# A change to a kernel

A Trainium2 kernel in Tile for eight cores. Each change is traced through the code before it is run; then its result is given, and at the end why.

## The reference

~~~python
import numpy as np
import jax
import jax.numpy as jnp
def _softmax(x, axis=-1):
    return jax.nn.softmax(x, axis=axis)
def _gelu(x):
    return jax.nn.gelu(x, approximate=True)
def _silu(x):
    return jax.nn.silu(x)
def _sigmoid(x):
    return jax.nn.sigmoid(x)
def _layernorm(x, axis=-1, eps=1e-05):
    m = jnp.mean(x, axis=axis, keepdims=True)
    v = jnp.var(x, axis=axis, keepdims=True)
    return (x - m) / jnp.sqrt(v + eps)
def _scatter_add(tgt, idx, src, axis=0):
    return tgt.at[idx].add(src)
def _segment_sum(src, seg, n):
    return jax.ops.segment_sum(src, seg, n)
kernel_name = 'mk_adj_ffn_d1_adj_r2_e0c368'
def setup_float32(seed: int=0):
    np.random.seed(seed)
    _w = jnp.asarray
    def _rec_inputs():
        import jax
        import jax.numpy as jnp
        _gk = jax.random.key(0)
        x = -0.0003929 + 0.9999 * jax.random.normal(jax.random.fold_in(_gk, 1), (128, 64, 128), jnp.float32)
        _w = (1.0 + jnp.arange(64, dtype=jnp.float32)) ** (-0.5)
        _w = _w / _w.mean()
        _pij = jnp.clip(0.0625 * _w[:, None] * _w[None, :], 0.0, 1.0)
        _a = jax.random.uniform(jax.random.fold_in(_gk, 2), (64, 64)) < _pij
        _a = jnp.logical_or(_a, jnp.swapaxes(_a, -1, -2))
        _a = jnp.logical_or(_a, jnp.eye(64, dtype=bool))
        _af = _a.astype(jnp.float32)
        _af = _af * jax.random.uniform(jax.random.fold_in(_gk, 3), (64, 64), jnp.float32, 0.05, 1)
        adj = _af
        return (x, adj)
    x, adj = _rec_inputs()
    def _L0_gnn_setup():
        import jax, jax.numpy as jnp
        import numpy as np
        EPS = 1e-05
        def _batchnorm(x, gamma, beta):
            mu = jnp.mean(x, axis=0)
            var = jnp.var(x, axis=0)
            return (x - mu) * jax.lax.rsqrt(var + EPS) * gamma + beta
        key = jax.random.key(0)
        ks = jax.random.split(key, 4)
        b, n, d, h, o = (32, 1024, 128, 256, 128)
        features = jax.random.normal(ks[0], (b, n, d), dtype=jnp.float32)
        A = jax.random.uniform(ks[1], (n, n), dtype=jnp.float32)
        lim1 = float(np.sqrt(6.0 / (d + h)))
        W1 = jax.random.uniform(ks[2], (h, d), minval=-lim1, maxval=lim1, dtype=jnp.float32)
        b1 = jnp.zeros((h,), jnp.float32)
        lim2 = float(np.sqrt(6.0 / (h + o)))
        W2 = jax.random.uniform(ks[3], (o, h), minval=-lim2, maxval=lim2, dtype=jnp.float32)
        b2 = jnp.zeros((o,), jnp.float32)
        g1 = jnp.ones((h,), jnp.float32)
        be1 = jnp.zeros((h,), jnp.float32)
        g2 = jnp.ones((o,), jnp.float32)
        be2 = jnp.zeros((o,), jnp.float32)
        return {'features': features, 'A': A, 'W1': W1, 'b1': b1, 'g1': g1, 'be1': be1, 'W2': W2, 'b2': b2, 'g2': g2, 'be2': be2}
    _L0_gnn_all = _L0_gnn_setup()
    _L0_gnn_in = {k: v for k, v in _L0_gnn_all.items() if k in ('W1', 'b1', 'g1', 'be1', 'W2', 'b2', 'g2', 'be2')}
    del _L0_gnn_all
    def _L0_ffn_setup():
        import jax, jax.numpy as jnp
        import numpy as np
        N_EXPERTS = 8
        TOP_K = 2
        key = jax.random.key(0)
        ks = jax.random.split(key, 5)
        B, T, C, E, H = (8, 1024, 128, 8, 341)
        scale = 1.0 / np.sqrt(C)
        return {'x': jax.random.normal(ks[0], (B, T, C), dtype=jnp.float32), 'router_w': jax.random.normal(ks[1], (E, C), dtype=jnp.float32) * scale, 'w1': jax.random.normal(ks[2], (E, H, C), dtype=jnp.float32) * scale, 'w2': jax.random.normal(ks[3], (E, C, H), dtype=jnp.float32) * (1.0 / np.sqrt(H)), 'w3': jax.random.normal(ks[4], (E, H, C), dtype=jnp.float32) * scale}
    _L0_ffn_all = _L0_ffn_setup()
    _L0_ffn_in = {k: v for k, v in _L0_ffn_all.items() if k in ('router_w', 'w1', 'w2', 'w3')}
    del _L0_ffn_all
    return {'x': x, 'adj': adj, 'L0_gnn_W1': _L0_gnn_in['W1'], 'L0_gnn_b1': _L0_gnn_in['b1'], 'L0_gnn_g1': _L0_gnn_in['g1'], 'L0_gnn_be1': _L0_gnn_in['be1'], 'L0_gnn_W2': _L0_gnn_in['W2'], 'L0_gnn_b2': _L0_gnn_in['b2'], 'L0_gnn_g2': _L0_gnn_in['g2'], 'L0_gnn_be2': _L0_gnn_in['be2'], 'L0_ffn_router_w': _L0_ffn_in['router_w'], 'L0_ffn_w1': _L0_ffn_in['w1'], 'L0_ffn_w2': _L0_ffn_in['w2'], 'L0_ffn_w3': _L0_ffn_in['w3']}
def reference_float32(x, adj, L0_gnn_W1, L0_gnn_b1, L0_gnn_g1, L0_gnn_be1, L0_gnn_W2, L0_gnn_b2, L0_gnn_g2, L0_gnn_be2, L0_ffn_router_w, L0_ffn_w1, L0_ffn_w2, L0_ffn_w3):
    import jax
    import jax.numpy as jnp
    def _L0_gnn_ref(features, A, W1, b1, g1, be1, W2, b2, g2, be2):
        import jax, jax.numpy as jnp
        import numpy as np
        EPS = 1e-05
        def _batchnorm(x, gamma, beta):
            mu = jnp.mean(x, axis=0)
            var = jnp.var(x, axis=0)
            return (x - mu) * jax.lax.rsqrt(var + EPS) * gamma + beta
        b, n, d = features.shape
        A_norm = A + jnp.eye(n, dtype=A.dtype)
        deg = jnp.sum(A_norm, axis=0) + jnp.sum(A_norm, axis=1) - jnp.diagonal(A_norm)
        dinv = jax.lax.rsqrt(deg)
        A_hat = A_norm * dinv[:, None] * dinv[None, :]
        agg = jnp.einsum('nm,bmd->bnd', A_hat, features)
        x = agg.reshape(-1, d)
        h = jax.nn.relu(_batchnorm(x @ W1.T + b1, g1, be1))
        out = h @ W2.T + b2
        out = _batchnorm(out, g2, be2)
        return out.reshape(b, n, -1)
    def _L0_ffn_ref(x, router_w, w1, w2, w3):
        import jax, jax.numpy as jnp
        import numpy as np
        N_EXPERTS = 8
        TOP_K = 2
        B, T, C = x.shape
        flat = x.reshape(-1, C)
        logits = flat @ router_w.T
        probs = jax.nn.softmax(logits, axis=-1)
        topk_probs, topk_idx = jax.lax.top_k(probs, TOP_K)
        topk_probs = topk_probs / (jnp.sum(topk_probs, axis=-1, keepdims=True) + 1e-09)
        onehot = jax.nn.one_hot(topk_idx, N_EXPERTS, dtype=flat.dtype)
        gates = jnp.einsum('nk,nke->ne', topk_probs, onehot)
        h1 = jnp.einsum('nc,ehc->neh', flat, w1)
        h3 = jnp.einsum('nc,ehc->neh', flat, w3)
        h = jax.nn.silu(h1) * h3
        y = jnp.einsum('neh,ech->nec', h, w2)
        out = jnp.einsum('ne,nec->nc', gates, y)
        return out.reshape(B, T, C)
    x = x + _L0_gnn_ref(_layernorm(x, axis=-1), adj, L0_gnn_W1, L0_gnn_b1, L0_gnn_g1, L0_gnn_be1, L0_gnn_W2, L0_gnn_b2, L0_gnn_g2, L0_gnn_be2)
    x = x + _L0_ffn_ref(_layernorm(x, axis=-1), L0_ffn_router_w, L0_ffn_w1, L0_ffn_w2, L0_ffn_w3)
    return x
_drawn_inputs = setup_float32
def setup_float32(seed=0):
    import zlib
    import numpy as np
    out = dict(_drawn_inputs(seed))
    spreads = {'L0_gnn_b1': (0.0, 0.1),
     'L0_gnn_g1': (1.0, 0.2),
     'L0_gnn_be1': (0.0, 0.1),
     'L0_gnn_b2': (0.0, 0.1),
     'L0_gnn_g2': (1.0, 0.2),
     'L0_gnn_be2': (0.0, 0.1)}
    factors = {}
    for name, (base, spread) in spreads.items():
        noise = np.random.default_rng([zlib.crc32(name.encode()), seed]).standard_normal(out[name].shape)
        drawn = base * np.exp(spread * noise) if base else spread * noise
        out[name] = jnp.asarray(drawn.astype(out[name].dtype))
    for name, factor in factors.items():
        out[name] = (out[name] * factor).astype(out[name].dtype)
    return out
def setup_inputs():
    return {k: jnp.asarray(v).astype(jnp.bfloat16) for k, v in setup_float32(0).items()}
def reference(**inputs):
    out = reference_float32(**{k: v.astype(jnp.float32) for k, v in inputs.items()})
    return jax.tree.map(lambda v: v.astype(jnp.bfloat16), out)
~~~

## The kernel

This version passes the check below.

~~~python
import concourse.bass as bass
import concourse.tile as tile
from concourse import mybir
from concourse.libnrt import PhysicalAddress, fabric_of
from concourse.replica_groups import get_dma_mask_from_physical, logical_to_physical_core_id
BF = mybir.dt.bfloat16
F32 = mybir.dt.float32
AF = mybir.ActivationFunctionType
ALU = mybir.AluOpType
AX = mybir.AxisListType
ET = mybir.EngineType
EPS = 1e-5
TOK = 1024
NT = 8
E, H, C = 8, 341, 128
T, Q = 11, 31
NG = 2
KP = 124
NCH = NG * T
HU = 114
CAP = 64
def input_shard_spec():
    return {"x": (("core_a", "core_b", "hbm"), None, None)}
def kernel(tc, ins, outs):
    nc = tc.nc
    with (
        tc.sbuf_pool(name="const", bufs=1) as cp,
        tc.sbuf_pool(name="act", bufs=4) as wp,
        tc.psum_pool(name="ps", bufs=1) as pp,
        tc.manual_schedule(engines={ET.PE, ET.Activation, ET.DVE, ET.Pool, ET.SP}),
    ):
        body(tc, nc, ins, outs[0], cp, wp, pp)
def body(tc, nc, ins, out, cp, wp, pp):
    V, S, G, PE = nc.vector, nc.scalar, nc.gpsimd, nc.tensor
    group = [list(range(8))]
    def sb(shape, dt, name, pool=cp, **kw):
        return pool.tile(shape, dt, name=name, **kw)
    def psum(name, tag, dt):
        return pp.tile([128, 512 if dt is F32 else 1024], dt, name=name, tag=tag, bufs={"g": 6, "w": 1, "d": 1}[tag])
    def psg(name, dt=F32):
        return psum(name, "g", dt)
    def psw(name, dt=F32):
        return psum(name, "w", dt)
    def psd(name, dt=F32):
        return psum(name, "d", dt)
    x_tok = sb([128, NT, C], BF, "x_tok")
    adj = sb([128, 64], BF, "adj")
    xr = ins["x"].rearrange("b n c -> (b n) c").rearrange("(t p) c -> p t c", p=128)
    w1n = sb([128, 2, 128], BF, "w1n")
    w2n = sb([128, 256], BF, "w2n")
    rwn = sb([8, 128], BF, "rwn")
    bn = sb([128, 6], BF, "bn")
    nat = {nm: sb([KP, NG, T * C], BF, nm + "nat") for nm in ("w1", "w3")}
    nat["w2"] = sb([C, E, H], BF, "w2nat")
    for t in (0, 2):
        nc.sync.dma_start(out=x_tok[:, t:t + 2, :], in_=xr[:, t:t + 2, :])
    nc.sync.dma_start(out=w1n[:], in_=ins["L0_gnn_W1"].rearrange("(j p) c -> p j c", p=128))
    for t in (4, 6):
        nc.sync.dma_start(out=x_tok[:, t:t + 2, :], in_=xr[:, t:t + 2, :])
    nc.sync.dma_start(out=w2n[:], in_=ins["L0_gnn_W2"][:, :])
    nc.sync.dma_start(out=rwn[:], in_=ins["L0_ffn_router_w"][:, :])
    for nm in ("w1", "w3"):
        nc.sync.dma_start(
            out=nat[nm][:],
            in_=ins["L0_ffn_" + nm].rearrange("e h c -> (e h c)").rearrange("(g p f) -> p g f", g=NG, p=KP))
    rank = nc.sync.partition_id()
    epsc = sb([128, 1], F32, "epsc")
    V.memset(epsc[:], EPS)
    warm = sb([128, 1], F32, "warm")
    S.activation(warm[:], epsc[:], AF.Sqrt)
    ones_f = sb([128, 128], F32, "ones_f")
    id_f = sb([128, 128], F32, "id_f")
    id2 = sb([64, 2, 64], F32, "id2")
    a64 = sb([64, 2, 64], F32, "a64")
    mhalf = sb([128, 4], F32, "mhalf")
    V.memset(mhalf[:], -0.5)
    G.memset(ones_f[:], 1.0)
    G.affine_select(out=id_f[:], in_=ones_f[:], compare_op=ALU.is_equal, fill=0.0, base=0,
                    pattern=[[-1, 128]], channel_multiplier=1)
    G.dma_start(out=adj[:], in_=ins["adj"][:, :].unsqueeze(0).to_broadcast([2, 64, 64]))
    G.dma_start(out=bn[:, 0:2], in_=ins["L0_gnn_g1"].rearrange("(j p) -> p j", p=128))
    G.dma_start(out=bn[:, 2:4], in_=ins["L0_gnn_be1"].rearrange("(j p) -> p j", p=128))
    jmat = sb([128, 1], BF, "jmat")
    V.memset(jmat[:], 1.0 / C)
    ident = sb([128, 128], BF, "ident")
    V.tensor_copy(ident[:], id_f[:])
    offd = sb([128, 64], BF, "offd")
    for pb in (slice(0, 64), slice(64, 128)):
        V.tensor_scalar(offd[pb, :], id_f[pb, pb], -1.0, 1.0, ALU.mult, ALU.add)
    cmat = sb([128, 128], BF, "cmat")
    V.tensor_scalar(cmat[:], id_f[:], -1.0 / C, None, ALU.add)
    def keep_warm(ps, n):
        for _ in range(n):
            PE.matmul(ps[:, 0:128], lhsT=ident[:], rhs=ident[:], start=True, stop=True)
    idle0 = psw("idle0")
    keep_warm(idle0, 13)
    twice = lambda m: m.unsqueeze(1).to_broadcast([64, 2, 64])
    flat = lambda m: m.rearrange("p a b -> p (a b)")
    V.tensor_copy(id2[:], twice(id_f[0:64, 0:64]))
    dg = psg("dg")
    st = sb([128, NT, 6], F32, "st")
    mv = sb([128, NT, 2], F32, "mv")
    rstd = sb([128, NT], F32, "rstd")
    xTn = sb([128, 2, 512], BF, "xTn")
    w1T = sb([128, 256], BF, "w1T_gnn")
    w1c = sb([128, 256], BF, "w1c")
    w2T = sb([128, 264], BF, "w2T_gnn")
    gs = sb([128, NT, 256], BF, "gs")
    junk = sb([128, 64], F32, "junk")
    rsum = sb([128, 1], F32, "rsum")
    dinv = sb([128, 1], F32, "dinv")
    ahs = sb([64, 3, 64], F32, "ahs")
    V.memset(ahs[:], 0.0)
    ahT = sb([128, 128], BF, "ahT")
    def ln_stats(t):
        V.bn_stats(st[:, t, :], x_tok[:, t, :])
    def ln_aggr(t):
        V.bn_aggr(mv[:, t, :], st[:, t, :])
    def ln_sqrt(hf):
        sl = slice(4 * hf, 4 * hf + 4)
        S.activation(rstd[:, sl], mv[:, sl, 1], AF.Sqrt, bias=epsc[:, 0:1], scale=1.0)
    def ln_rec(hf):
        sl = slice(4 * hf, 4 * hf + 4)
        V.reciprocal(rstd[:, sl], rstd[:, sl])
    xT_ps = [psd("xT_ps0", BF), psg("xT_ps1", BF)]
    def x_trans(ts):
        for t in ts:
            PE.transpose(xT_ps[t // 4][:, t % 4 * 128:(t % 4 + 1) * 128], x_tok[:, t, :], ident[:])
    g_ps = {}
    def lin1(t):
        if t % 2 == 0:
            g_ps[t] = psg(f"g{t}")
        g = g_ps[t // 2 * 2][:, (t % 2) * 256:(t % 2) * 256 + 256]
        g_ps[t, 0] = g
        PE.matmul(g, lhsT=xTn[:, t // 4, (t % 4) * 128:(t % 4 + 1) * 128], rhs=w1c[:], start=True, stop=True)
    def lin1_out(t, eng):
        if eng is S:
            S.activation(gs[:, t, :], g_ps[t, 0], AF.Identity, scale=rstd[:, t:t + 1])
        else:
            eng.tensor_scalar(gs[:, t, :], g_ps[t, 0], rstd[:, t:t + 1], None, ALU.mult)
    x_trans(range(4))
    keep_warm(idle0, 1)
    wt_ps = psg("wt_ps", BF)
    for j in range(2):
        PE.transpose(wt_ps[:, j * 128:(j + 1) * 128], w1n[:, j, :], ident[:])
    keep_warm(idle0, 2)
    x_trans(range(4, 6))
    S.copy(xTn[:, 0, :], xT_ps[0][:, 0:512])
    for t in range(4):
        ln_stats(t)
    G.tensor_tensor(a64[:], twice(adj[0:64, :]), id2[:], ALU.add)
    upto = sb([128, 128], BF, "upto")
    iot = sb([128, CAP, 8], BF, "iot")
    G.affine_select(out=upto[:], in_=ones_f[:], compare_op=ALU.is_ge, fill=0.0, base=0,
                    pattern=[[1, 128]], channel_multiplier=-1)
    G.iota(iot[:], pattern=[[1, CAP], [0, 8]], base=1, channel_multiplier=0, allow_small_or_imprecise_dtypes=True)
    for t in range(4):
        ln_aggr(t)
    ln_sqrt(0)
    V.scalar_tensor_tensor(junk[:], adj[:], 1.0, offd[:], ALU.mult, ALU.mult, accum_out=rsum[:])
    PE.matmul(dg[:, 0:1], lhsT=flat(a64[:]), rhs=ones_f[0:64, 0:1], start=True, stop=True)
    S.copy(w1T[:], wt_ps[:, 0:256])
    S.activation(dinv[:], dg[:, 0:1], AF.Sqrt, bias=rsum[:, 0:1], scale=1.0)
    ln_stats(4)
    ln_rec(0)
    for t in (5, 6):
        ln_stats(t)
    w1c_ps = psg("w1c_ps")
    PE.matmul(w1c_ps[:, 0:256], lhsT=cmat[:], rhs=w1T[:], start=True, stop=True)
    S.copy(w1c[:], w1c_ps[:, 0:256])
    x_trans(range(6, 8))
    keep_warm(psg("idle1"), 2)
    V.reciprocal(dinv[:], dinv[:])
    V.tensor_scalar(ahs[:, 1, :], a64[:, 0, :], dinv[0:64, 0:1], None, ALU.mult)
    ln_stats(7)
    for t in range(4, 8):
        ln_aggr(t)
    for t in range(4):
        lin1(t)
    ahT_ps = psw("ahT_ps")
    for b in range(2):
        PE.matmul(ahT_ps[:, 64 * b:64 * b + 64], lhsT=flat(ahs[:, 1 - b:3 - b, :]), rhs=id_f[0:64, 0:64],
                  start=True, stop=True)
    S.copy(xTn[:, 1, :], xT_ps[1][:, 0:512])
    lin1_out(0, S)
    lin1_out(1, S)
    lin1_out(2, V)
    lin1_out(3, V)
    ln_sqrt(1)
    S.activation(ahT[:], ahT_ps[:, 0:128], AF.Identity, scale=dinv[:, 0:1])
    S.dma_start(out=nat["w2"][:], in_=ins["L0_ffn_w2"].rearrange("e c h -> c e h"))
    ln_rec(1)
    for t in range(4, 8):
        lin1(t)
    for j in range(2):
        PE.transpose(wt_ps[:, 256 + j * 128:256 + (j + 1) * 128], w2n[:, j * 128:(j + 1) * 128], ident[:])
    PE.transpose(wt_ps[:, 512:520], rwn[:], ident[0:8, 0:8])
    for t in range(4, 8):
        lin1_out(t, V if t == 6 else S)
    S.copy(w2T[:], wt_ps[:, 256:520])
    h_ps = [[None, None], [None, None]]
    st1 = sb([128, 2, 2, 6], F32, "st1")
    for nh in range(2):
        for j in range(2):
            p = psg(f"h{j}{nh}")
            for t in range(4):
                PE.matmul(p[:, t * 128:(t + 1) * 128], lhsT=gs[:, 4 * nh + t, j * 128:(j + 1) * 128], rhs=ahT[:],
                          start=True, stop=True)
            V.bn_stats(st1[:, j, nh, :], p[:])
            h_ps[j][nh] = p
    G.dma_start(out=bn[:, 4:5], in_=ins["L0_gnn_g2"].rearrange("(j p) -> p j", p=128))
    G.dma_start(out=bn[:, 5:6], in_=ins["L0_gnn_be2"].rearrange("(j p) -> p j", p=128))
    xT = sb([128, 2, 512], BF, "xT")
    def reorder(eng, dst, src, **kw):
        d = dst.rearrange("c (a b p) -> c a p b", a=2, b=2)
        s = src.rearrange("c (a p b) -> c a p b", a=2, b=2)
        if kw:
            eng.activation(d, s, AF.Identity, **kw)
        else:
            eng.copy(d, s)
    wT = {nm: sb([128, E, 3 * HU], BF, nm + "T") for nm in ("w1", "w3")}
    w2p = sb([C, E, 3 * HU], BF, "w2p")
    w2x = sb([HU, 3 * E, C], BF, "w2x")
    for m in (wT["w1"], wT["w3"], w2p):
        G.memset(m[:, :, H:], 0.0)
    def wtrans(nm, j0):
        ps = {0: psg, 16: psd, 8: psw}[j0](f"tp{nm}{j0}", BF)
        n = min(8, NCH - j0)
        for i in range(n):
            g, t = divmod(j0 + i, T)
            PE.transpose(ps[:, i * KP:(i + 1) * KP], nat[nm][:, g, t * C:(t + 1) * C], ident[0:KP, 0:KP])
        def evac(eng):
            for g in range(NG):
                a, b = max(j0, g * T), min(j0 + n, g * T + T)
                if a < b:
                    d = wT[nm][:, 4 * g:4 * g + 4, (a - g * T) * Q:(b - g * T) * Q]
                    (S.copy if eng is S else V.tensor_copy)(
                        d.rearrange("c e (t q) -> c t e q", q=Q),
                        ps[:, (a - j0) * KP:(b - j0) * KP].rearrange("c (t e q) -> c t e q", e=4, q=Q))
        return evac
    def w2_perm(e0, e1):
        G.tensor_copy(w2p[:, e0:e1, 0:H].rearrange("c e (t q) -> c e t q", q=Q),
                      nat["w2"][:, e0:e1, :].rearrange("c e (q t) -> c e t q", t=T))
    def w2_trans(b, ps, a=0, z=8):
        for i in range(a, z):
            e, k = divmod(8 * b + i, 3)
            PE.transpose(ps[0:HU, i * C:(i + 1) * C], w2p[:, e, k * HU:(k + 1) * HU], ident[:])
        def evac(eng, a=0, z=8):
            (S.copy if eng is S else V.tensor_copy)(
                w2x[:, 8 * b + a:8 * b + z, :].rearrange("p a b -> p (a b)"), ps[0:HU, a * C:z * C])
        return evac
    def exchange(src, n, name):
        rcv = sb([128, 8, n], F32, name)
        with tc.collective(replica_groups=group, shared_outs=[rcv[:]], sems=1, stream=name) as cc:
            inc = cc.remote_dma_broadcast_einops(rcv[:], src, remote_sem=cc.sems[0], repeat="R p f -> S p R f")
            cc.wait_inc(cc.sems[0], inc, acquire=[rcv[:]])
        return rcv
    G.tensor_copy(xT[:, 0, :].rearrange("c (a b p) -> c a p b", a=2, b=2),
                  xTn[:, 0, :].rearrange("c (a p b) -> c a p b", a=2, b=2))
    reorder(S, xT[:, 1, :], xTn[:, 1, :])
    rwc_ps = psw("rwc_ps")
    PE.matmul(rwc_ps[:, 0:8], lhsT=cmat[:], rhs=w2T[:, 256:264], start=True, stop=True)
    rwf = sb([128, 16], F32, "rwf")
    rwb = sb([128, 2, 16], BF, "rwb")
    S.copy(rwf[:, 0:8], rwc_ps[:, 0:8])
    r1 = exchange(st1[:].rearrange("p a b c -> p (a b c)"), 24, "bn1")
    G.tensor_copy(rwf[:, 8:16:2], rwf[:, 1:8:2])
    G.tensor_copy(rwf[:, 9:16:2], rwf[:, 0:8:2])
    wtrans("w1", 0)(S)
    ev = wtrans("w1", 16)
    ev1 = wtrans("w1", 8)
    ev1(S)
    ev(V)
    ev3 = [wtrans("w3", 0), wtrans("w3", 16), wtrans("w3", 8)]
    keep_warm(psg("idle3"), 8)
    bnf = sb([128, 6], F32, "bnf")
    V.tensor_copy(bnf[:], bn[:])
    V.tensor_copy(rwb[:, 0, :], rwf[:])
    V.tensor_tensor(rwb[:, 1, :], rwf[:], rwb[:, 0, :], ALU.subtract)
    cmg = sb([128, 128], F32, "cmg")
    rwg = sb([128, 16], F32, "rwg")
    G.tensor_scalar(cmg[:], cmat[:], bnf[:, 4:5], 1.0, ALU.mult, ALU.mult)
    G.tensor_scalar(rwg[:], rwf[:], bnf[:, 4:5], 1.0, ALU.mult, ALU.mult)
    w2_perm(0, 1)
    mv1 = sb([128, 2, 2], F32, "mv1")
    sd1 = sb([128, 2], F32, "sd1")
    rs1 = sb([128, 2], F32, "rs1")
    gm1 = sb([128, 2], F32, "gm1")
    bi1 = sb([128, 2], F32, "bi1")
    nbe1 = sb([128, 1], F32, "nbe1")
    V.tensor_scalar(nbe1[:], bnf[:, 3:4], -1.0, None, ALU.mult)
    for j in range(2):
        V.bn_aggr(mv1[:, j, :], r1[:, :, 12 * j:12 * j + 12])
    S.activation(sd1[:], mv1[:, :, 1], AF.Sqrt, bias=epsc[:, 0:1], scale=1.0)
    V.tensor_tensor(gm1[:], mv1[:, :, 0], bnf[:, 0:2], ALU.mult)
    V.scalar_tensor_tensor(bi1[:, 0:1], sd1[:, 0:1], bnf[:, 2:3], gm1[:, 0:1], ALU.mult, ALU.subtract)
    V.scalar_tensor_tensor(bi1[:, 1:2], sd1[:, 1:2], nbe1[:, 0:1], gm1[:, 1:2], ALU.mult, ALU.add)
    V.reciprocal(rs1[:], sd1[:])
    w2s = sb([128, 2, 128], BF, "w2s")
    for j in range(2):
        G.tensor_scalar(w2s[:, j, :], w2T[:, j * 128:(j + 1) * 128], rs1[:, j:j + 1], 1.0, ALU.mult, ALU.mult)
    w2_perm(1, 3)
    u = sb([128, 2, TOK], BF, "u")
    for nh in range(2):
        sl = slice(nh * 512, (nh + 1) * 512)
        S.activation(u[:, 0, sl], h_ps[0][nh][:], AF.Relu, bias=bi1[:, 0:1], scale=bnf[:, 0:1])
        V.tensor_scalar(u[:, 1, sl], h_ps[1][nh][:], bnf[:, 1:2], bi1[:, 1:2], ALU.mult, ALU.max)
    def reorder_v(dst, src):
        V.tensor_scalar(dst.rearrange("c (a b p) -> c a p b", a=2, b=2),
                        src.rearrange("c (a p b) -> c a p b", a=2, b=2), nml[:, 0:1], None, ALU.add)
    ob = sb([128, 2, 512], BF, "ob")
    st2 = sb([128, 2, 6], F32, "st2")
    mvl = sb([128, 2], F32, "mvl")
    nml = sb([128, 1], F32, "nml")
    o_ps = []
    for nh in range(2):
        p = psg(f"o{nh}")
        for j in range(2):
            PE.matmul(p[:], lhsT=w2s[:, j, :],
                      rhs=u[:, j, nh * 512:(nh + 1) * 512], start=(j == 0), stop=(j == 1))
        if nh == 0:
            ev3[1](V)
        V.bn_stats(st2[:, nh, :], p[:])
        o_ps.append(p)
    r2 = exchange(st2[:].rearrange("p a b -> p (a b)"), 12, "bn2")
    ev3[2](S)
    ev3[0](S)
    ev2 = [w2_trans(0, psg("tpw20", BF))]
    ev2[0](S, 0, 4)
    xm = [psg("xm0"), psw("xm1")]
    tile_of = lambda m, t: m[:, t // 4, (t % 4) * 128:(t % 4 + 1) * 128]
    def centred(hf, src, w, start):
        for i in range(4):
            PE.matmul(xm[hf][:, i * 128:(i + 1) * 128], lhsT=tile_of(src, 4 * hf + i), rhs=w,
                      start=start and i == 0, stop=False, skip_group_check=True)
    def logits(src, w, start):
        for i in range(8):
            for k in range(2):
                PE.matmul(lg[:, i * 8:(i + 1) * 8], lhsT=tile_of(src, i), rhs=w[:, k, i % 2 * 8:i % 2 * 8 + 8],
                          start=start and i == 0 and k == 0, stop=False, skip_group_check=True)
    for hf in range(2):
        centred(hf, xT, cmat[:], True)
    lg = psd("lg")
    logits(xT, rwb, True)
    idle2 = psg("idle2")
    keep_warm(idle2, 22)
    V.bn_aggr(mvl[:], st2[:].rearrange("p a b -> p (a b)"))
    V.tensor_scalar(nml[:], mvl[:, 0:1], -1.0, None, ALU.mult)
    reorder(S, ob[:, 0, :], o_ps[0][:], bias=nml[:, 0:1], scale=1.0)
    reorder_v(ob[:, 1, :], o_ps[1][:])
    w2_perm(3, 5)
    mv2 = sb([128, 2], F32, "mv2")
    sd2 = sb([128, 1], F32, "sd2")
    rs2 = sb([128, 1], F32, "rs2")
    s2 = sb([128, 1], F32, "s2")
    dmg = sb([128, 1], F32, "dmg")
    t2 = sb([128, 1], F32, "t2")
    t2b = sb([128, 1], BF, "t2b")
    cms = sb([128, 128], BF, "cms")
    rsf = sb([128, 16], F32, "rsf")
    rsb = sb([128, 2, 16], BF, "rsb")
    V.bn_aggr(mv2[:], r2[:].rearrange("p a b -> p (a b)"))
    ev2[0](S, 4, 8)
    S.activation(sd2[:], mv2[:, 1:2], AF.Sqrt, bias=epsc[:, 0:1], scale=1.0)
    zb = sb([128, 1], F32, "zb")
    S.activation(zb[:], sd2[:], AF.Silu, scale=0.0)
    V.scalar_tensor_tensor(dmg[:], mvl[:, 0:1], mv2[:, 0:1], bnf[:, 4:5], ALU.subtract, ALU.mult)
    V.reciprocal(rs2[:], sd2[:])
    V.tensor_scalar(cms[:], cmg[:], rs2[:, 0:1], None, ALU.mult)
    V.scalar_tensor_tensor(t2b[:], dmg[:], rs2[:, 0:1], bnf[:, 5:6], ALU.mult, ALU.add)
    V.tensor_scalar(rsf[:], rwg[:], rs2[:, 0:1], None, ALU.mult)
    V.tensor_copy(rsb[:, 0, :], rsf[:])
    V.tensor_tensor(rsb[:, 1, :], rsf[:], rsb[:, 0, :], ALU.subtract)
    w2_perm(5, 6)
    w2_perm(6, 8)
    ohl = sb([128, 4, 2, 128], BF, "ohl")
    G.memset(ohl[:], 0.0)
    V.scalar_tensor_tensor(t2[:], dmg[:], rs2[:, 0:1], bnf[:, 5:6], ALU.mult, ALU.add)
    V.tensor_tensor(s2[:], rs2[:], bnf[:, 4:5], ALU.mult)
    t2row = t2b[:, 0:1].to_broadcast([128, 128])
    def centred_t2(hf):
        PE.matmul(xm[hf][:].rearrange("p (t c) -> p t c", t=4), lhsT=t2row,
                  rhs=cmat[:].unsqueeze(1).to_broadcast([128, 4, 128]), start=False, stop=False, skip_group_check=True)
    centred(0, ob, cms[:], False)
    centred_t2(0)
    logits(ob, rsb, False)
    PE.matmul(lg[:, 0:64].rearrange("p (t e) -> p t e", e=16), lhsT=t2row,
              rhs=rwb[:, 0:1, :].to_broadcast([128, 4, 16]), start=False, stop=True, skip_group_check=True)
    centred_t2(1)
    centred(1, ob, cms[:], False)
    ones_b = sb([128, 1], BF, "ones_b")
    V.memset(ones_b[:], 1.0)
    m8 = sb([128, 8, 8], F32, "m8")
    mk = sb([128, 8, 8], BF, "mk")
    posm = sb([128, 8, 8], BF, "posm")
    flag = sb([1, 1], mybir.dt.int32, "flag")
    lgv = lg[:, 0:64].rearrange("p (t e) -> p t e", e=8)
    bc = lambda a: a.to_broadcast([128, 8, 8])
    sqj = sb([128, 128], BF, "sqj")
    ss = [sb([128, 4], F32, f"ss{h}") for h in range(2)]
    rs = sb([128, 8], F32, "rs")
    rr = sb([128, 8], F32, "rr")
    xh = sb([128, NT, 128], BF, "xh")
    def sumsq(hf, ts=range(4)):
        for t in ts:
            S.activation(sqj[:], xm[hf][:, t * 128:(t + 1) * 128], AF.Square, accum_out=ss[hf][:, t:t + 1])
    def rstd2(hf):
        sl = slice(4 * hf, 4 * hf + 4)
        V.tensor_scalar(rs[:, sl], ss[hf][:], 1.0 / C, EPS, ALU.mult, ALU.add)
        for a in (4 * hf, 4 * hf + 2) if hf == 0 else ():
            G.tensor_tensor(rr[:, a:a + 2], rs[:, a:a + 2], mhalf[:, 0:2], ALU.pow)
        if hf == 1:
            G.tensor_tensor(rr[:, sl], rs[:, sl], mhalf[:], ALU.pow)
    sumsq(0)
    sumsq(1)
    for t in range(8):
        V.max(m8[:, t, :], lgv[:, t, :])
    rstd2(0)
    V.tensor_tensor(mk[:], lgv, bc(m8[:, :, 1:2]), ALU.is_ge)
    ev2.append(w2_trans(1, psg("tpw21", BF), 0, 4))
    pos = psg("pos")
    PE.matmul(pos[:, 0:64], lhsT=upto[:], rhs=mk[:].rearrange("p t e -> p (t e)"), start=True, stop=True)
    PE.matmul(lg[0:1, 128:192], lhsT=ones_b[:], rhs=mk[:].rearrange("p t e -> p (t e)"), start=True, stop=True)
    keep_warm(idle2, 12)
    ev2[1](V, 0, 4)
    V.tensor_tensor(posm[:], pos[:, 0:64].rearrange("p (t e) -> p t e", e=8), mk[:], ALU.mult)
    def xhat(t, eng):
        src = xm[t // 4][:, (t % 4) * 128:(t % 4 + 1) * 128]
        if eng is S:
            S.activation(xh[:, t, :], src, AF.Identity, scale=rr[:, t:t + 1])
        else:
            V.tensor_scalar(xh[:, t, :], src, rr[:, t:t + 1], None, ALU.mult)
    oh = sb([128, NT, CAP, 8], BF, "oh")
    xs = [sb([128, 4, 2, 4, CAP], BF, f"xs{h}") for h in range(2)]
    def onehot(eng, t, dst):
        eng.tensor_tensor(dst, iot[:], posm[:, t:t + 1, :].to_broadcast([128, CAP, 8]), ALU.is_equal)
    def to_slots(t, m, dst, eng, nm):
        p = psg(f"{nm}{t}")
        PE.matmul(p[:], lhsT=xh[:, t, :], rhs=m.rearrange("p k i -> p (k i)"), start=True, stop=True)
        def evac(e=eng, a0=0, a1=4):
            (S.copy if e is S else V.tensor_copy)(
                dst[:, a0:a1, (t % 4) // 2, t % 2::2, :], p[:].rearrange("c (k a i) -> c a i k", a=4, i=2)[:, a0:a1])
        return evac
    dd, th, den, ex, em, em2 = (sb([128, 8, 8], F32, n) for n in ("dd", "th", "den", "ex", "em", "em2"))
    gt = sb([128, 8, 8], BF, "gt")
    s12 = sb([128, 8, 1], F32, "s12")
    def gates_a():
        V.tensor_tensor(dd[:], lgv, bc(m8[:, :, 0:1]), ALU.subtract)
    def gates_b(step):
        if step == 0:
            V.tensor_tensor(dd[:], dd[:], bc(rr[:].unsqueeze(2)), ALU.mult)
        if step == 1:
            S.activation(th[:], dd[:], AF.Tanh, bias=zb[:, 0:1], scale=0.5)
    def gates_c(step):
        if step == 0:
            G.tensor_scalar(den[:], th[:], -1.0, 1.0, ALU.mult, ALU.add)
            V.reciprocal(den[:], den[:])
            G.tensor_scalar(ex[:], th[:], 1.0, 1.0, ALU.add, ALU.mult)
            G.tensor_tensor(ex[:], ex[:], den[:], ALU.mult)
            G.tensor_tensor(em[:], ex[:], mk[:], ALU.mult)
        if step == 1:
            V.scalar_tensor_tensor(em2[:], ex[:], 1e-9, em[:], ALU.mult, ALU.add)
            V.tensor_reduce(s12[:, :, 0], em2[:], AX.X, ALU.add)
            V.reciprocal(s12[:], s12[:])
        if step == 2:
            G.tensor_tensor(gt[:], em[:], bc(s12[:]), ALU.mult)
    def gated(eng, t, dst, m):
        eng.tensor_tensor(dst, m.rearrange("p k i -> p i k"), gt[:, t, :].unsqueeze(2).to_broadcast([128, 8, CAP]), ALU.mult)
    ohT = sb([128, NT, 4, 128], BF, "ohT")
    def from_slots(t0, ms, dst, eng, nm):
        p = psg(f"{nm}{t0}", BF)
        for i, m in enumerate(ms):
            for a in range(4):
                PE.transpose(p[:, (4 * i + a) * 128:(4 * i + a + 1) * 128],
                             m[:, 2 * a:2 * a + 2, :].rearrange("p i k -> p (i k)"), ident[:])
        copy = S.copy if eng is S else V.tensor_copy
        if t0 < 4:
            copy(dst.rearrange("p t a k -> p (t a k)"), p[:])
            return
        v = p[:].rearrange("p (t a k) -> p t a k", t=2, a=4)
        copy(dst[:, :, 0:3, :], v[:, :, 0:3, :])
        for k in range(2):
            ps = slice(64 * k, 64 * k + 64)
            V.tensor_copy(ohl[ps, t0 - 4:t0 - 2, k, :], v[ps, :, 3, :])
    x1T = sb([128, 2, 512], BF, "x1T")
    def resid(hf):
        G.tensor_scalar(x1T[:, hf, :], ob[:, hf, :], s2[:, 0:1], t2[:, 0:1], ALU.mult, ALU.add)
        G.tensor_tensor(x1T[:, hf, :], x1T[:, hf, :], xT[:, hf, :], ALU.add)
    def up(src, n, nm, split=False):
        s = sb([HU, 512], BF, "s", wp, bufs=6)
        h = sb([HU, 512], BF, "h", wp, bufs=8)
        parts = (slice(0, 1), slice(1, 2)) if split else (slice(0, 2),)
        w = 512 // len(parts)
        ps = []
        for j, ss_ in enumerate(parts):
            ps.append((psg(f"p1_{nm}_{n}_{j}"), psg(f"p3_{nm}_{n}_{j}")))
            for p, nw in zip(ps[j], ("w1", "w3")):
                for i in range(2):
                    e, k = divmod(2 * n + i, 3)
                    x = src[:, e // 2, ss_, 1:3, :] if e % 2 else src[:, e // 2, ss_, 0:4:3, :]
                    PE.matmul(p[0:HU, i * w // 2:(i + 1) * w // 2].rearrange("p (s x k) -> p s x k", x=2, k=CAP),
                              lhsT=wT[nw][:, e, k * HU:(k + 1) * HU], rhs=x, start=True, stop=True)
        def cut(j, c):
            return s[:, c], h[:, c], ps[j][0][0:HU, c.start - j * w:c.stop - j * w], \
                ps[j][1][0:HU, c.start - j * w:c.stop - j * w]
        def act(c=slice(0, 512)):
            s_, _, p1, _ = cut(c.start // w, c)
            S.activation(s_, p1, AF.Silu)
        def fin(c=slice(0, 512)):
            s_, h_, _, p3 = cut(c.start // w, c)
            V.tensor_tensor(h_, p3, s_, ALU.mult)
        return h, act, fin
    def down(yb, h, n, split=False):
        for i in range(2):
            e, k = divmod(2 * n + i, 3)
            for s in range(2):
                bank, o = (yb[s], e % 2 * 128) if isinstance(yb, list) else (yb, (e % 2 * 2 + s) * 128)
                PE.matmul(bank[:, o:o + 128], lhsT=h[:, (2 * s + i if split else 2 * i + s) * 128:][:, 0:128],
                          rhs=w2x[:, 2 * n + i, :], start=(e % 2 == 0 and k == 0 and (s == 0 or isinstance(yb, list))),
                          stop=(k == 2), skip_group_check=True)
    Y = [sb([128, 4, 2, 2, 128], BF, f"Y{h}") for h in range(2)]
    def y_half(eng, dst, src):
        (S.copy if eng is S else V.tensor_copy)(dst, src)
    Yl = sb([128, 2, 2, 128], BF, "Yl")
    def combine_last(bank, o, t):
        for k in range(2):
            PE.matmul(bank[:, o:o + 128], lhsT=ohl[:, t - 4, k, :], rhs=Yl[:, (t + k) % 2, t % 4 // 2, :],
                      start=False, stop=k == 1, skip_group_check=True)
    def y_out(hf, a, yb):
        v = yb[:].rearrange("p (e s c) -> p e s c", e=2, s=2)
        if hf == 1:
            y_half(S, Y[hf][0:64, a], v[0:64])
            for x in range(2):
                y_half(S if a == 2 else V, Y[hf][64:128, a, x], v[64:128, 1 - x])
            return
        yt = sb([128, 2, 2, 128], BF, "yt", wp, bufs=3)
        S.copy(yt[:].rearrange("p e s c -> p (e s c)"), yb[:])
        nc.sync.dma_start(out=Y[hf][0:64, a], in_=yt[0:64])
        for x in range(2):
            nc.sync.dma_start(out=Y[hf][64:128, a, x], in_=yt[64:128, 1 - x])
    def combine(bank, o, t, src, eps_, first, last):
        for a in eps_:
            PE.matmul(bank[:, o:o + 128], lhsT=ohT[:, t, a, :], rhs=src[:, a, t % 2, (t % 4) // 2, :],
                      start=first and a == eps_[0], stop=False, skip_group_check=True)
        if last:
            PE.matmul(bank[:, o:o + 128], lhsT=tile_of(x1T, t), rhs=ident[:], start=False, stop=t < 4,
                      skip_group_check=True)
    def overflow(hf):
        def own(shape, dt, name):
            return sb(shape, dt, f"{name}_o{hf}")
        p1, p3 = (psg(f"{n}_o{hf}") for n in ("p1", "p3"))
        psb = psw(f"psb_o{hf}", BF)
        xhT, gsm, gT, tsel, esel, gTd, gB, s, h = (
            own([128, 512], BF, "xhT"), own([128, 4, 8], BF, "gsm"), own([32, 128], BF, "gT"),
            own([32, 4], F32, "tsel"), own([32, 8], BF, "esel"), own([32, 4, 128], BF, "gTd"),
            own([HU, 512], BF, "gB"), own([HU, 512], BF, "s"), own([HU, 512], BF, "h"))
        for t in range(4):
            PE.transpose(psb[:, t * 128:(t + 1) * 128], xh[:, 4 * hf + t, :], ident[:])
        S.copy(xhT[:], psb[:, 0:512])
        V.scalar_tensor_tensor(gsm[:], posm[:, 4 * hf:4 * hf + 4, :], float(CAP), gt[:, 4 * hf:4 * hf + 4, :], ALU.is_gt,
                               ALU.mult)
        PE.transpose(psb[0:32, 512:640], gsm[:].rearrange("p t e -> p (t e)"), ident[:])
        V.tensor_copy(gT[:], psb[0:32, 512:640])
        idv = id_f[0:32, 0:32].rearrange("p (t e) -> p t e", e=8)
        V.tensor_reduce(tsel[:], idv, AX.X, ALU.add)
        for i in range(2):
            V.tensor_tensor(esel[:, i::2], idv[:, 0, i::2], idv[:, 2, i::2], ALU.add)
            for t in (1, 3):
                V.tensor_tensor(esel[:, i::2], esel[:, i::2], idv[:, t, 1 - i::2], ALU.add)
        V.tensor_tensor(gTd[:], gT[:].unsqueeze(1).to_broadcast([32, 4, 128]),
                        tsel[:].unsqueeze(2).to_broadcast([32, 4, 128]), ALU.mult)
        acc = psw(f"acc_o{hf}")
        for e in range(E):
            PE.matmul(p3[0:HU, :], lhsT=esel[:, e:e + 1].to_broadcast([32, HU]),
                      rhs=gTd[:].rearrange("p t k -> p (t k)"), start=True, stop=True)
            S.copy(gB[:], p3[0:HU, :])
            for k in range(3):
                ks = slice(k * HU, (k + 1) * HU)
                PE.matmul(p1[0:HU, :], lhsT=wT["w1"][:, e, ks], rhs=xhT[:], start=True, stop=True)
                PE.matmul(p3[0:HU, :], lhsT=wT["w3"][:, e, ks], rhs=xhT[:], start=True, stop=True)
                S.activation(s[:], p1[0:HU, :], AF.Silu)
                V.tensor_tensor(h[:], p3[0:HU, :], s[:], ALU.mult)
                V.tensor_tensor(h[:], h[:], gB[:], ALU.mult)
                PE.matmul(acc[:], lhsT=w2x[:, 3 * e + k, :], rhs=h[:], start=e == 0 and k == 0,
                          stop=e == E - 1 and k == 2)
        V.tensor_tensor(x1T[:, hf, :], x1T[:, hf, :], acc[:], ALU.add)
    y = {}
    yo = [sb([128, 512], BF, f"yo{hf}") for hf in range(2)]
    gath = sb([128, 8, 2, 512], BF, "gath")
    rank0 = lambda arm: arm.logical - arm.logical % 8
    orow = out.rearrange("b n c -> (b n) c").rearrange("(r h a p b) c -> h a p r (b c)", r=8, h=2, a=2, b=2)
    def evac(hf, a0, a1, eng=S):
        (S.copy if eng is S else V.tensor_copy)(yo[hf][:, a0 * 256:a1 * 256], y[hf][a0][:, 0:(a1 - a0) * 256])
    def send(cc, pieces):
        for arm in tc.SwitchCoreId([ET.Pool], n=128):
            r = arm.logical % 8
            dst = PhysicalAddress.from_phys(logical_to_physical_core_id(rank0(arm)))
            for k, hf, a, ps in pieces:
                cs = slice(a * 256, (a + 1) * 256)
                g = gath[ps, :, hf, cs]
                if r == 0:
                    if k == 0:
                        cc.wait_entry_barrier(synchronizes=[gath[:]])
                    cc.wait_inc(cc.sems[k], sum(
                        get_dma_mask_from_physical(logical_to_physical_core_id(arm.logical + q),
                                                   arm.pa.phys).bit_count() for q in range(1, 8)), acquire=[g])
                else:
                    cc.remote_dma(g[:, r, :], yo[hf][ps, cs], remote_sem=cc.sems[k], pid=dst.pnc, routing_id=dst.rid,
                                  dma_engine_mask=get_dma_mask_from_physical(arm.pa.phys, dst.phys))
        with tc.If(rank == 0):
            for a in range(2):
                nc.sync.dma_start(out=orow[pieces[0][1], a][:, 0:1, :],
                                  in_=yo[pieces[0][1]][:, a * 256:(a + 1) * 256].unsqueeze(1))
            for _, hf, a, ps in pieces:
                nc.sync.dma_start(out=orow[hf, a][ps, 1:8, :], in_=gath[ps, 1:8, hf, a * 256:(a + 1) * 256])
    ND = 12
    IF0, IF1 = 14, 20
    def moe(cc):
        hs, fv = {}, []
        yb = {}
        def downs(n):
            hf, k = divmod(n, ND)
            a = k // 3
            if k % 3 == 0:
                yb[hf, a] = (psd, psw)[a % 2](f"y{hf}{a}")
                if (hf, a) == (1, 3):
                    yb[hf, a] = [yb[hf, a], psg("y13b")]
            down(yb[hf, a], hs.pop(n), k, split=n == 0)
            if k % 3 == 2 and n < 2 * ND - 4:
                y_out(hf, a, yb[hf, a])
        def spread(n):
            if n == 0:
                evs[3](S, 1, 4)
                gates_a()
                gates_b(0)
            if n == 1:
                gates_b(1)
            if n == 2:
                gates_c(0)
            if n in (1, 2, 3, 4):
                xhat(n + 3, S)
            if n == 2:
                ev2.append(w2_trans(1, psg("tpw21b", BF), 4, 8))
            if n == 3:
                ev2[2](V, 4, 8)
                gates_c(1)
            if n == 4:
                gates_c(2)
                for t in range(4):
                    gated(G, t, oh_g[:, t], oh[:, t])
            if n == 7:
                for t in range(4, 8):
                    gated(G, t, oh_g[:, t], oh[:, t])
                resid(1)
            if n in (3, 4, 5, 6):
                onehot(V, n + 1, oh[:, n + 1])
            if n == 5:
                ev2.append(w2_trans(2, psg("tpw22", BF)))
                ev2[3](V, 0, 4)
            if n == 6:
                ev2[3](V, 4, 8)
            if n in (6, 7, 8, 9):
                to_slots(n - 2, oh[:, n - 2], xs[1], S, "d")()
            if n in (10, 12, 15, 16):
                t0 = {10: 0, 12: 2, 15: 4, 16: 6}[n]
                from_slots(t0, [oh_g[:, t0], oh_g[:, t0 + 1]], ohT[:, t0:t0 + 2], V if n == 10 else S, "t")
            if n == 8:
                fv.append(nc.values_load(flag[0:1, 0:1], engines=[ET.PE, ET.Activation, ET.DVE],
                                         min_val=1, max_val=128,
                                         skip_runtime_bounds_check_because="the number of a 128-token tile's tokens"))
            if n in (IF0, IF1):
                with tc.If(fv[0] > CAP):
                    overflow(n // ND)
            if n == 18:
                y[0] = [psg("yt0")]
                for t in range(4):
                    combine(y[0][0], t * 128, t, Y[0], range(4), t == 0, True)
                evac(0, 0, 2)
                send(cc, [(a, 0, a, slice(0, 128)) for a in range(2)])
        for n in range(2 * ND):
            hf, k = divmod(n, ND)
            h, act, fin = up(xs[hf], k, str(hf), split=n == 0)
            hs[n] = h
            for c in (slice(0, 256), slice(256, 512)) if n in (0, 2 * ND - 1) else (slice(0, 512),):
                act(c)
                fin(c)
            spread(n)
            if n >= 2:
                downs(n - 2)
        y_out(1, 2, yb[1, 2])
        y[1] = [psg("yt1a"), psg("yt1b")]
        tiles = [(a, 4 + 2 * a + i, i * 128) for a in range(2) for i in range(2)]
        downs(2 * ND - 2)
        for a, t, o in tiles[:2]:
            combine(y[1][a], o, t, Y[1], (0, 1), o == 0, True)
        downs(2 * ND - 1)
        for a, t, o in tiles[2:]:
            combine(y[1][a], o, t, Y[1], (0, 1), o == 0, True)
        for a, t, o in tiles:
            combine(y[1][a], o, t, Y[1], (2,), False, False)
        for a in range(2):
            (S.copy, V.tensor_copy)[a](Yl[:, :, a, :], yb[1, 3][a][:, 0:256].rearrange("p (e c) -> p e c", e=2))
        for a in range(2):
            for _, t, o in tiles[2 * a:2 * a + 2]:
                combine_last(y[1][a], o, t)
            evac(1, a, a + 1, (S, V)[a])
        send(cc, [(2 + 2 * a + k, 1, a, slice(64 * k, 64 * k + 64)) for a in range(2) for k in range(2)])
    oh_g = sb([128, NT, 8, CAP], BF, "oh_g")
    for t in range(4):
        xhat(t, S)
    for t in range(4):
        onehot(V, t, oh[:, t])
        if t == 0:
            rstd2(1)
    evs = [to_slots(t, oh[:, t], xs[0], S, "d") for t in range(4)]
    for t in range(4):
        evs[t](S if t < 2 else V, 0, 1)
    evs[0](S, 1, 4)
    evs[1](S, 1, 4)
    evs[2](V, 1, 4)
    V.tensor_reduce(flag[:], lg[0:1, 128:192], AX.X, ALU.max)
    resid(0)
    with tc.collective(replica_groups=group, shared_outs=[gath[:]], sems=6, stream="out") as cc:
        moe(cc)
~~~

## The check

Each version is built for the chip and then run in the instruction-level simulator with its race detector on. The run must end, and the outputs must be finite and agree with the reference within bounds. A version can fail by a data race, a semaphore race, a deadlock, NaN or inf, wrong values, a read of memory that it has not written, or a refusal by the build. The simulator fills memory that was never written with NaN and refuses most reads of bytes that still belong to an earlier tile. Tile gives a tile its slot at its first write; tiles of one tag take their slots in the order in which the code first writes them, while other ready work may be reordered; a deadlock over slots is found when the kernel is built. The race detector takes semaphore waits and drains, with what follows from them, as order. Queue order serves between TensorE's matmuls and transposes, except in the row-tile case below; on another engine it does not order a compute instruction's write after an earlier compute instruction's read, whatever the distance. It also counts as data races, when nothing orders them, two engines on one PSUM bank and 32-partition quadrant, reads included; two matmuls from different row tiles of one tiling mode into one bank and quadrant; and two Pool instructions in which different Q7 cores both read or both write the same 16 partitions, the cores being counted from each operand's start partition. A wait on an engine's compute instruction covers its earlier compute instructions. Most reads of SBUF or PSUM bytes last written under another tensor's name are refused, padding included.

## Change 1, to the kernel above

~~~diff
--- before.py
+++ after.py
@@ -153,7 +153,7 @@
     iot = sb([128, CAP, 8], BF, "iot")
     G.affine_select(out=upto[:], in_=ones_f[:], compare_op=ALU.is_ge, fill=0.0, base=0,
                     pattern=[[1, 128]], channel_multiplier=-1)
-    G.iota(iot[:], pattern=[[1, CAP], [0, 8]], base=1, channel_multiplier=0, allow_small_or_imprecise_dtypes=True)
+    G.iota(iot[:], pattern=[[1, CAP], [0, 8]], base=1001, channel_multiplier=0, allow_small_or_imprecise_dtypes=True)
     for t in range(4):
         ln_aggr(t)
     ln_sqrt(0)
@@ -557,7 +557,7 @@
         for t in range(4):
             PE.transpose(psb[:, t * 128:(t + 1) * 128], xh[:, 4 * hf + t, :], ident[:])
         S.copy(xhT[:], psb[:, 0:512])
-        V.scalar_tensor_tensor(gsm[:], posm[:, 4 * hf:4 * hf + 4, :], float(CAP), gt[:, 4 * hf:4 * hf + 4, :], ALU.is_gt,
+        V.scalar_tensor_tensor(gsm[:], posm[:, 4 * hf:4 * hf + 4, :], 0.0, gt[:, 4 * hf:4 * hf + 4, :], ALU.is_gt,
                                ALU.mult)
         PE.transpose(psb[0:32, 512:640], gsm[:].rearrange("p t e -> p (t e)"), ident[:])
         V.tensor_copy(gT[:], psb[0:32, 512:640])
@@ -669,7 +669,7 @@
                                          min_val=1, max_val=128,
                                          skip_runtime_bounds_check_because="the number of a 128-token tile's tokens"))
             if n in (IF0, IF1):
-                with tc.If(fv[0] > CAP):
+                with tc.If(fv[0] > 0):
                     overflow(n // ND)
             if n == 18:
                 y[0] = [psg("yt0")]
~~~

### Trace

1. The diff, hunk by hunk.
 - Hunk 1: `iot` (`[128, CAP, 8]`, bf16) now counts from 1001 instead of 1. `onehot` reads it, and through `oh` so do `xs`, `oh_g`, `ohT` and `ohl`.
 - Hunk 2: in `overflow`, the mask threshold on `posm` goes from 64 to 0.0. It touches `gsm`, then `gT`, `gTd`, `gB`.
 - Hunk 3: the branch at n = 14 and n = 20 tests `fv[0] > 0`. No tag, shape, tile or semaphore is added.

2. Iota values. The range 1001 to 1064 rounds in bf16 to multiples of 4 or 8, all at least 1000, and the call carries `allow_small_or_imprecise_dtypes=True`. `posm` is an inclusive count over 128 partitions times a 0/1 mask, so it lies in 0..128. `is_equal` therefore never holds, and `oh` is all zero and written in full for t = 0..7.

3. Can the zero path make a NaN? `to_slots` multiplies finite `xh` by zeros, giving `xs` = 0. `up` gives 0, Silu(0) = 0, `h` = 0, `Y` = 0. `gated` gives 0 times `gt`, so `ohT` and `ohl` are zero. The combine then leaves only `tile_of(x1T, t)` times `ident`. The whole MoE result must come from `overflow`.

4. Is the branch taken? `flag` is the maximum over 64 column counts of `mk`. Every token has at least two experts at or above its second largest logit, so the maximum is at least 1, and `fv[0] > 0` holds on every core. The body uses only PE, ScalarE and VectorE, which are the three engines in `values_load`. The condition is implied by `min_val=1`; no printed line shows a constant comparison being rejected.

5. Gates for all tokens. `gsm` = (`posm` > 0) times `gt` selects exactly the chosen pairs, since `posm` > 0 iff `mk` = 1. Odd tiles hold swapped expert columns (`rwf[:, 8:16:2]` from `rwf[:, 1:8:2]`). Does `esel` undo that? For i = 0, e = 0: `idv[:, 0, 0]` plus `idv[:, 2, 0]`, then t = 1, 3 add `idv[:, t, 1]`. That is column e on even tiles and e^1 on odd ones; 4·hf keeps the parity. `tsel[p, t]` is 1 for p // 8 == t, so `gTd` is block selected and the K = 32 matmul puts each token's gate for expert e on all 114 rows.

6. Expert arithmetic. `xhT` is `xh` transposed, tiles 4hf..4hf+3, the same column order as `x1T[:, hf, :]`. For e = 0..7, k = 0..2 the slices `wT[..][:, e, ks]` and `w2x[:, 3e+k]` match, and column 341 is zeroed by the memset. `acc` starts at e = 0, k = 0 and stops at e = 7, k = 2, its bank to itself. The extra bf16 rounding is of the size of the output's own.

7. Are the inputs written by then? `xh` for 4..7 comes at n = 1..4, `gt` at n = 4, `resid(1)` at n = 7, the last `w2x` at n = 6. Tiles 0..3 are combined at n = 18, after n = 14; tiles 4..7 after the loop, past n = 20. Both updates land in time.

8. PSUM slots. Tag "w" has one buffer. At n = 14, `spread` precedes `downs(12)`; `downs(11)` closed y03 and `y_out` copied it. `psb` takes the slot, then `acc` after `gT` is copied out. y11 wants it at n = 17. At n = 20, `downs(17)` closed y11; y13 comes at n = 23. Since the slot order is the code's and each of these tiles is done before the next is first written, nothing circular is introduced.

9. Bank conflicts now actually executed. `psb` holds the ScalarE read, the later TensorE transpose and the VectorE read in one bank, all within one tile; Tile orders same-bank pairs of different engines in one tensor. In `p3` the K = 32 matmul and the K = 128 matmul share a bank, with `S.copy(gB[:], p3[0:HU, :])` between them: the copy depends on the first and the second on the copy. The row-tile question is closed by that chain.

10. SBUF reuse. `s`, `h` and `gB` are single tiles across 24 rounds; each rewrite follows a tracked reader. All VectorE operands start at partition 0. `gT` and `tsel` are separate inputs of legal types.

11. Weighing. The change routes every token through `overflow`, with the slot path at zero. The riskiest part is `overflow` running with its bank sharing in `p3` and `psb`, closed by `S.copy(gB[:], p3[0:HU, :])` and by same-tensor bank ordering. The residual doubt is the always-true condition at build. The forecast is a pass.

Verdict before the run: it passes the check (chance of passing: 88 in 100).

### Result

The version gave wrong values.

~~~text
AssertionError: relative error 2.931536e-01 > 2e-2
assert 0.2931536468362307 < 0.02
~~~

## Trying a fix

The message gives a relative error of 0.293 against a bound of 0.02. `overflow(hf)` handles tiles 4·hf to 4·hf+3, but both branches call `overflow(n // ND)`. `ND` is 12, and both `IF0` = 14 and `IF1` = 20 divide to 1. `overflow(1)` therefore runs twice and `overflow(0)` never. `iot` from 1001 zeroes the slot path, so `x1T[:, 0, :]` gets no expert term and `x1T[:, 1, :]` gets it twice: every token is wrong by one whole expert term. The call is older than the change; `fv[0] > 0` together with the emptied slots exposes it. A repair can run half 0 at n = 14, before its combine at n = 18, and half 1 at n = 20. Choosing by `n == IF1` does this and keeps both branch positions, unlike moving `IF0` below 12. The other `divmod(n, ND)` uses index real chunks and stay.

~~~diff
--- before.py
+++ after.py
@@ -671,5 +671,5 @@
             if n in (IF0, IF1):
                 with tc.If(fv[0] > 0):
-                    overflow(n // ND)
+                    overflow(int(n == IF1))
             if n == 18:
                 y[0] = [psg("yt0")]
~~~

Each half now gets its expert sum exactly once: half 0 after `resid(0)` and `gt`, before the combine at n = 18, and half 1 before the final combines. The PSUM tags, the shapes and the branch places stay the same; the tile names end in `_o0` for the first call. The index arithmetic of `gT`, `tsel` and `esel` holds for both halves. The remaining risk is a fault particular to half 0, such as an ordering of `x1T[:, 0, :]`, which looks covered by tracked dependencies. Chance of passing: 93 in 100.

The patched version passed the check.

The run confirms that with half 0 at n = 14 and half 1 at n = 20 the values agree with the reference; the patched version was not run on a chip. `overflow(int(n == IF1))` cures the fault and gives up nothing of the change: all expert output still comes from `overflow`. The kernel above carries the same call behind `fv[0] > CAP`, so the line should be mended there too; no run tested it under that condition.

## Why change 1 failed

The rule that decides the case is in the printed code: `overflow(hf)` must be called once with each half, because it adds its sum in place into `x1T[:, hf, :]`. The step number n counts 12 chunks to a half, but both branches lie in the second dozen, so n // ND cannot tell them apart.

Before the change, `fv[0] > CAP` guarded the call, and the slot path supplied the expert output of both halves. The pass of that kernel suggests that the branch was not taken on these inputs, but that was not run separately. By the code this is an index error, so a chip would compute the same wrong result.

The trace in hindsight. Step 7 went wrong. It stated "Tiles 0..3 are combined at n = 18, after n = 14" and "Both updates land in time", which assumed that the branch at n = 14 works on half 0. The argument `overflow(n // ND)`, printed as context in the third hunk, was never evaluated. Step 4 followed the branch as far as its condition, and steps 5 to 7 took both values of `hf` for granted.

Since step 3 had already shown that all expert output comes from `overflow`, half 0 is missing before any question of timing. Step 11 repeated the mistake when it stated "The change routes every token through `overflow`": the tokens of tiles 0 to 3 never went through it. It put the residual doubt on an always-true condition at build, yet the build got through and the comparison with the reference failed.

To carry over. When a change forces a branch that the test inputs had probably left untaken, evaluate the branch's own arguments with the real constants for each call, and check that the calls together cover every half exactly once.
